# Rework of the kernel's tail: PSUM banks and MLP order in the last super-batch, a three-queue split of its cell moves, and placing its dense features on the Vector engine

A Trainium2 kernel in raw Bass, reviewed for correctness before it was run.

## The reference

~~~python
import numpy as np
import jax
import jax.numpy as jnp
def _softmax(x, axis=-1):
    return jax.nn.softmax(x, axis=axis)
def _gelu(x):
    return jax.nn.gelu(x, approximate=True)
def _silu(x):
    return jax.nn.silu(x)
def _sigmoid(x):
    return jax.nn.sigmoid(x)
def _layernorm(x, axis=-1, eps=1e-05):
    m = jnp.mean(x, axis=axis, keepdims=True)
    v = jnp.var(x, axis=axis, keepdims=True)
    return (x - m) / jnp.sqrt(v + eps)
def _scatter_add(tgt, idx, src, axis=0):
    return tgt.at[idx].add(src)
def _segment_sum(src, seg, n):
    return jax.ops.segment_sum(src, seg, n)
kernel_name = 'mk_dlrm_tower_d1_rec_r8_b14fba'
def setup_inputs(seed: int=0):
    np.random.seed(seed)
    _w = jnp.asarray
    def _rec_inputs():
        import jax
        import jax.numpy as jnp
        _tk = jax.random.key(seed)
        dense_ctx = jax.random.normal(jax.random.fold_in(_tk, 190), (2048, 16), jnp.float32)
        ids = jnp.stack([jax.random.randint(jax.random.fold_in(_tk, 200 + f), (2048,), 0, v, jnp.int32) for f, v in enumerate([12500, 12500, 12500, 1250, 12500, 12500, 12500, 125000, 12500, 1250, 1000, 1000, 1250, 1000, 1250, 1250, 1250, 12500, 1000, 12500, 12500, 125000, 1000, 1250, 1000, 1250, 1000, 1000, 12500, 12500, 1000, 12500])], axis=1)
        tbl_0 = 0.05 * jax.random.normal(jax.random.fold_in(_tk, 500 + 0), (12500, 64), jnp.float32)
        tbl_1 = 0.05 * jax.random.normal(jax.random.fold_in(_tk, 500 + 1), (12500, 64), jnp.float32)
        tbl_2 = 0.05 * jax.random.normal(jax.random.fold_in(_tk, 500 + 2), (12500, 64), jnp.float32)
        tbl_3 = 0.05 * jax.random.normal(jax.random.fold_in(_tk, 500 + 3), (1250, 64), jnp.float32)
        tbl_4 = 0.05 * jax.random.normal(jax.random.fold_in(_tk, 500 + 4), (12500, 64), jnp.float32)
        tbl_5 = 0.05 * jax.random.normal(jax.random.fold_in(_tk, 500 + 5), (12500, 64), jnp.float32)
        tbl_6 = 0.05 * jax.random.normal(jax.random.fold_in(_tk, 500 + 6), (12500, 64), jnp.float32)
        tbl_7 = 0.05 * jax.random.normal(jax.random.fold_in(_tk, 500 + 7), (125000, 64), jnp.float32)
        tbl_8 = 0.05 * jax.random.normal(jax.random.fold_in(_tk, 500 + 8), (12500, 64), jnp.float32)
        tbl_9 = 0.05 * jax.random.normal(jax.random.fold_in(_tk, 500 + 9), (1250, 64), jnp.float32)
        tbl_10 = 0.05 * jax.random.normal(jax.random.fold_in(_tk, 500 + 10), (1000, 64), jnp.float32)
        tbl_11 = 0.05 * jax.random.normal(jax.random.fold_in(_tk, 500 + 11), (1000, 64), jnp.float32)
        tbl_12 = 0.05 * jax.random.normal(jax.random.fold_in(_tk, 500 + 12), (1250, 64), jnp.float32)
        tbl_13 = 0.05 * jax.random.normal(jax.random.fold_in(_tk, 500 + 13), (1000, 64), jnp.float32)
        tbl_14 = 0.05 * jax.random.normal(jax.random.fold_in(_tk, 500 + 14), (1250, 64), jnp.float32)
        tbl_15 = 0.05 * jax.random.normal(jax.random.fold_in(_tk, 500 + 15), (1250, 64), jnp.float32)
        tbl_16 = 0.05 * jax.random.normal(jax.random.fold_in(_tk, 500 + 16), (1250, 64), jnp.float32)
        tbl_17 = 0.05 * jax.random.normal(jax.random.fold_in(_tk, 500 + 17), (12500, 64), jnp.float32)
        tbl_18 = 0.05 * jax.random.normal(jax.random.fold_in(_tk, 500 + 18), (1000, 64), jnp.float32)
        tbl_19 = 0.05 * jax.random.normal(jax.random.fold_in(_tk, 500 + 19), (12500, 64), jnp.float32)
        tbl_20 = 0.05 * jax.random.normal(jax.random.fold_in(_tk, 500 + 20), (12500, 64), jnp.float32)
        tbl_21 = 0.05 * jax.random.normal(jax.random.fold_in(_tk, 500 + 21), (125000, 64), jnp.float32)
        tbl_22 = 0.05 * jax.random.normal(jax.random.fold_in(_tk, 500 + 22), (1000, 64), jnp.float32)
        tbl_23 = 0.05 * jax.random.normal(jax.random.fold_in(_tk, 500 + 23), (1250, 64), jnp.float32)
        tbl_24 = 0.05 * jax.random.normal(jax.random.fold_in(_tk, 500 + 24), (1000, 64), jnp.float32)
        tbl_25 = 0.05 * jax.random.normal(jax.random.fold_in(_tk, 500 + 25), (1250, 64), jnp.float32)
        tbl_26 = 0.05 * jax.random.normal(jax.random.fold_in(_tk, 500 + 26), (1000, 64), jnp.float32)
        tbl_27 = 0.05 * jax.random.normal(jax.random.fold_in(_tk, 500 + 27), (1000, 64), jnp.float32)
        tbl_28 = 0.05 * jax.random.normal(jax.random.fold_in(_tk, 500 + 28), (12500, 64), jnp.float32)
        tbl_29 = 0.05 * jax.random.normal(jax.random.fold_in(_tk, 500 + 29), (12500, 64), jnp.float32)
        tbl_30 = 0.05 * jax.random.normal(jax.random.fold_in(_tk, 500 + 30), (1000, 64), jnp.float32)
        tbl_31 = 0.05 * jax.random.normal(jax.random.fold_in(_tk, 500 + 31), (12500, 64), jnp.float32)
        _rk = jax.random.fold_in(_tk, 7)
        W_top1 = 0.0441942 * jax.random.normal(jax.random.fold_in(_tk, 801), (512, 512), jnp.float32)
        W_top2 = 0.0441942 * jax.random.normal(jax.random.fold_in(_tk, 802), (512, 256), jnp.float32)
        W_top3 = 0.0625 * jax.random.normal(jax.random.fold_in(_tk, 803), (256, 1), jnp.float32)
        b_top1 = jnp.zeros((512,), jnp.float32)
        b_top2 = jnp.zeros((256,), jnp.float32)
        return (dense_ctx, ids, tbl_0, tbl_1, tbl_2, tbl_3, tbl_4, tbl_5, tbl_6, tbl_7, tbl_8, tbl_9, tbl_10, tbl_11, tbl_12, tbl_13, tbl_14, tbl_15, tbl_16, tbl_17, tbl_18, tbl_19, tbl_20, tbl_21, tbl_22, tbl_23, tbl_24, tbl_25, tbl_26, tbl_27, tbl_28, tbl_29, tbl_30, tbl_31, W_top1, b_top1, W_top2, b_top2, W_top3)
    dense_ctx, ids, tbl_0, tbl_1, tbl_2, tbl_3, tbl_4, tbl_5, tbl_6, tbl_7, tbl_8, tbl_9, tbl_10, tbl_11, tbl_12, tbl_13, tbl_14, tbl_15, tbl_16, tbl_17, tbl_18, tbl_19, tbl_20, tbl_21, tbl_22, tbl_23, tbl_24, tbl_25, tbl_26, tbl_27, tbl_28, tbl_29, tbl_30, tbl_31, W_top1, b_top1, W_top2, b_top2, W_top3 = _rec_inputs()
    def _L0_rec_setup():
        import jax, jax.numpy as jnp
        import numpy as np
        NUM_FIELDS = 32
        key = jax.random.key(seed)
        x = jax.random.normal(key, (2048, NUM_FIELDS, 64), dtype=jnp.float32)
        return {'x': x}
    _L0_rec_all = _L0_rec_setup()
    _L0_rec_in = {k: v for k, v in _L0_rec_all.items() if k in ()}
    del _L0_rec_all
    return {'dense_ctx': dense_ctx, 'ids': ids, 'tbl_0': tbl_0, 'tbl_1': tbl_1, 'tbl_2': tbl_2, 'tbl_3': tbl_3, 'tbl_4': tbl_4, 'tbl_5': tbl_5, 'tbl_6': tbl_6, 'tbl_7': tbl_7, 'tbl_8': tbl_8, 'tbl_9': tbl_9, 'tbl_10': tbl_10, 'tbl_11': tbl_11, 'tbl_12': tbl_12, 'tbl_13': tbl_13, 'tbl_14': tbl_14, 'tbl_15': tbl_15, 'tbl_16': tbl_16, 'tbl_17': tbl_17, 'tbl_18': tbl_18, 'tbl_19': tbl_19, 'tbl_20': tbl_20, 'tbl_21': tbl_21, 'tbl_22': tbl_22, 'tbl_23': tbl_23, 'tbl_24': tbl_24, 'tbl_25': tbl_25, 'tbl_26': tbl_26, 'tbl_27': tbl_27, 'tbl_28': tbl_28, 'tbl_29': tbl_29, 'tbl_30': tbl_30, 'tbl_31': tbl_31, 'W_top1': W_top1, 'b_top1': b_top1, 'W_top2': W_top2, 'b_top2': b_top2, 'W_top3': W_top3}
def reference(dense_ctx, ids, tbl_0, tbl_1, tbl_2, tbl_3, tbl_4, tbl_5, tbl_6, tbl_7, tbl_8, tbl_9, tbl_10, tbl_11, tbl_12, tbl_13, tbl_14, tbl_15, tbl_16, tbl_17, tbl_18, tbl_19, tbl_20, tbl_21, tbl_22, tbl_23, tbl_24, tbl_25, tbl_26, tbl_27, tbl_28, tbl_29, tbl_30, tbl_31, W_top1, b_top1, W_top2, b_top2, W_top3):
    import jax
    import jax.numpy as jnp
    def _L0_rec_ref(x):
        import jax, jax.numpy as jnp
        import numpy as np
        NUM_FIELDS = 32
        n = x.shape[1]
        gram = jnp.einsum('bnd,bmd->bnm', x, x)
        rows, cols = jnp.triu_indices(n, k=1)
        inner_product = gram[:, rows, cols][..., None]
        return inner_product
    e = jnp.stack([tbl_0[ids[:, 0]], tbl_1[ids[:, 1]], tbl_2[ids[:, 2]], tbl_3[ids[:, 3]], tbl_4[ids[:, 4]], tbl_5[ids[:, 5]], tbl_6[ids[:, 6]], tbl_7[ids[:, 7]], tbl_8[ids[:, 8]], tbl_9[ids[:, 9]], tbl_10[ids[:, 10]], tbl_11[ids[:, 11]], tbl_12[ids[:, 12]], tbl_13[ids[:, 13]], tbl_14[ids[:, 14]], tbl_15[ids[:, 15]], tbl_16[ids[:, 16]], tbl_17[ids[:, 17]], tbl_18[ids[:, 18]], tbl_19[ids[:, 19]], tbl_20[ids[:, 20]], tbl_21[ids[:, 21]], tbl_22[ids[:, 22]], tbl_23[ids[:, 23]], tbl_24[ids[:, 24]], tbl_25[ids[:, 25]], tbl_26[ids[:, 26]], tbl_27[ids[:, 27]], tbl_28[ids[:, 28]], tbl_29[ids[:, 29]], tbl_30[ids[:, 30]], tbl_31[ids[:, 31]]], axis=1)
    z = _L0_rec_ref(e)
    z = z.reshape(z.shape[0], -1)
    h = jnp.concatenate([z, dense_ctx], axis=1)
    h = jnp.maximum(h @ W_top1 + b_top1, 0.0)
    h = jnp.maximum(h @ W_top2 + b_top2, 0.0)
    y = h @ W_top3
    return y
_drawn_inputs = setup_inputs
def setup_inputs(seed=0):
    import zlib
    import numpy as np
    out = dict(_drawn_inputs(seed))
    spreads = {'b_top1': (0.0, 0.1), 'b_top2': (0.0, 0.1)}
    factors = {}
    for name, (base, spread) in spreads.items():
        noise = np.random.default_rng([zlib.crc32(name.encode()), seed]).standard_normal(out[name].shape)
        drawn = base * np.exp(spread * noise) if base else spread * noise
        out[name] = jnp.asarray(drawn.astype(out[name].dtype))
    for name, factor in factors.items():
        out[name] = (out[name] * factor).astype(out[name].dtype)
    return out
~~~

## The kernel before

This version passed the check below.

~~~python
from contextlib import ExitStack
from itertools import count
import numpy as np
import concourse.bass as bass
from concourse import mybir
BATCH, FIELDS, DIM, DENSE = 2048, 32, 64, 16
HIDDEN1, HIDDEN2 = 512, 256
P = 128
TILES = 2
SUPER = TILES * P
SUPERS = BATCH // SUPER
HALF = FIELDS // 2
QUAD = P // FIELDS
QUADS = SUPER // QUAD
WARM_FIRST, WARM_NEXT, WARM_LAST = 40, 10, 32
SIDE = 2
SLOTS = 8
BATCH_Q = 16
GRAM_BATCHES = QUADS // BATCH_Q
GRAM_IN_SLOT = range(GRAM_BATCHES)
GROUP_F = 4
GROUPS = FIELDS // GROUP_F
CHUNKS = HALF // QUAD
OT1, OT2 = HIDDEN1 // P, HIDDEN2 // P
VOCAB = [12500, 12500, 12500, 1250, 12500, 12500, 12500, 125000, 12500, 1250, 1000, 1000, 1250, 1000, 1250, 1250,
         1250, 12500, 1000, 12500, 12500, 125000, 1000, 1250, 1000, 1250, 1000, 1000, 12500, 12500, 1000, 12500]
LOOKED_UP = sorted(range(FIELDS), key=lambda f: (VOCAB[f], f))[:17]
GATHERED = [f for f in range(FIELDS) if f not in LOOKED_UP]
SLOT_FIELD = LOOKED_UP + GATHERED
UNITS = len(LOOKED_UP)
FIRST_UNITS = 17
GATHERED_FIRST = [sum(slot >= FIRST_UNITS for slot in range(g * GROUP_F, (g + 1) * GROUP_F)) for g in range(GROUPS)]
GATHERS_IN = [sum(slot >= UNITS for slot in range(g * GROUP_F, (g + 1) * GROUP_F)) for g in range(GROUPS)]
TP = 125
SPAN = [VOCAB[f] // TP for f in LOOKED_UP]
SPAN_MAX = max(SPAN)
SPANS = sorted(set(SPAN))
assert all(span % 2 == 0 for span in SPANS)
CODE_AT = {span: sum(SPANS[:n]) for n, span in enumerate(SPANS)}
assert max(VOCAB[f] for f in LOOKED_UP) < 2048
SPAN_AT = [sum(SPAN[:u]) for u in range(UNITS + 1)]
PARTS = 3
RING = 4
FIRST_PIECES = [(0, 4), (4, UNITS)]
PIECE_OF = [p for p, (a, b) in enumerate(FIRST_PIECES) for _ in range(a, b)]
TURN_UNITS = [[]] + [[u] for u in range(GROUPS - 1)]
GRAM_UNITS = [[7, 8], [9, 10], [11, 12], [13, 14], [15, 16]]
assert [u for units in TURN_UNITS + GRAM_UNITS for u in units] == list(range(UNITS))
GRAM_UNITS += [[]] * (SLOTS - len(GRAM_UNITS))
READY_MADE = 3
assert READY_MADE < RING and READY_MADE <= UNITS and not any(GRAM_UNITS[SLOTS - READY_MADE + 1:])
SP_MOVES = 10
PAUSE = 384
MOVES = [(i, jq) for i in range(QUAD) for jq in range(QUAD)]
LAYER1_BEFORE, LAYER2_BEFORE, LAYER3_BEFORE = (4, 5), 6, 7
EMPTY = 2 * GROUPS
GRAM_EMPTY = 2
Y_EMPTY = 2
def slot_meaning():
    pair = {}
    for a in range(FIELDS):
        for b in range(a + 1, FIELDS):
            pair[a, b] = len(pair)
    rows = np.zeros((P, CHUNKS), np.int64)
    second = np.zeros((FIELDS, HALF), np.int32)
    for n in range(FIELDS):
        for j in range(HALF):
            second[n, j] = j <= n if n < HALF else n - HALF < j
            other = HALF + j if second[n, j] else j
            if n == HALF + j:
                row = len(pair) + j
            else:
                row = pair[tuple(sorted((SLOT_FIELD[n], SLOT_FIELD[other])))]
            rows[(j // CHUNKS) * FIELDS + n, j % CHUNKS] = row
    assert sorted(rows.ravel()) == list(range(HIDDEN1))
    return rows, np.tile(second, (QUAD, SIDE))
def build(nc, ids, tables, dense, w1, b1, w2, b2, w3, identity, second, looked_ids, codes, out):
    fp32, i32, bf16, fp16 = mybir.dt.float32, mybir.dt.int32, mybir.dt.bfloat16, mybir.dt.float16
    ALU, ACT, AX = mybir.AluOpType, mybir.ActivationFunctionType, mybir.AxisListType
    ids_v = ids.rearrange("(s t p) f -> s p t f", t=TILES, p=P)
    ctx = ExitStack()
    with ctx:
        def sb(name, shape, dt):
            return ctx.enter_context(nc.sbuf_tensor(name, shape, dt))
        def ps(name, shape, dt):
            return ctx.enter_context(nc.psum_tensor(name, shape, dt))
        def sem(name):
            return ctx.enter_context(nc.semaphore(name))
        index = sb("index", [P, SUPERS, TILES, FIELDS], i32)
        rows = sb("rows", [P, 2, FIELDS, TILES, DIM], fp32)
        emb_t = sb("emb_t", [P, P, FIELDS], fp32)
        folded = sb("folded", [P, 2, SIDE, HALF, QUADS], fp32)
        pairs = sb("pairs", [P, 2, QUAD, CHUNKS, QUADS], fp32)
        h1 = sb("h1", [P, OT1, SUPER], fp32)
        h2 = sb("h2", [P, OT2, SUPER], fp32)
        y = sb("y", [1, BATCH], fp32)
        pause = sb("pause", [P, PAUSE], fp32)
        w1_sb = sb("w1_sb", [P, CHUNKS, HIDDEN1], fp32)
        w2_sb = sb("w2_sb", [P, OT1, HIDDEN2], fp32)
        w3_sb = sb("w3_sb", [P, OT2], fp32)
        b1_sb = sb("b1_sb", [P, OT1], fp32)
        b2_sb = sb("b2_sb", [P, OT2], fp32)
        ident_sb = sb("ident_sb", [P, P], fp32)
        second_sb = sb("second_sb", [P, SIDE * HALF], i32)
        split_sb = sb("split_sb", [TP, SPAN_AT[-1], PARTS, DIM], bf16)
        codes_sb = sb("codes_sb", [TP, sum(SPANS)], fp16)
        codes_wide = sb("codes_wide", [TP, sum(SPANS), SUPER], fp16)
        whole_ids = index[:, 1:].rearrange("p s t f -> p (s t f)")[:, 0:UNITS * BATCH // P]
        half_ids = sb("half_ids", [P, UNITS * BATCH // P], fp16)
        place = sb("place", [TP, 2, UNITS, SUPER], fp16)
        scratch = nc.dram_tensor("ids_scratch", (SUPERS, UNITS, SUPER), fp16)
        onehot = sb("onehot", [TP, RING, SPAN_MAX, SUPER], bf16)
        spare = [(8, emb_t[0:TP].rearrange("p b f -> p (b f)")), (6, folded[0:TP].rearrange("p h i j q -> p (h i j q)")),
                 (3, rows[0:TP, 1, 0:UNITS].rearrange("p u t d -> p (u t d)"))]
        whole = []
        for many, flat in spare:
            first = len(whole)
            for u in range(first, min(first + many, UNITS)):
                whole.append(flat[:, (SPAN_AT[u] - SPAN_AT[first]) * DIM:(SPAN_AT[u + 1] - SPAN_AT[first]) * DIM])
        residue = [h1[0:TP].rearrange("p o b -> p (o b)"), pairs[0:TP, 0].rearrange("p i j q -> p (i j q)")]
        turn_ps = ps("turn_ps", [P, 2, GROUP_F, P], fp32)
        gram_ps = ps("gram_ps", [P, 2, TILES, BATCH_Q // TILES, 2, SIDE * HALF], fp32)
        mlp_ps = ps("mlp_ps", [P, 2, 2, SUPER], fp32)
        turn_bank = [mlp_ps[:, h].rearrange("p a b -> p (a b)").rearrange("p (k b) -> p k b", k=GROUP_F)
                     for h in range(2)] + [turn_ps[:, 0], turn_ps[:, 1]]
        first_index_loaded = sem("first_index_loaded")
        index_loaded = sem("index_loaded")
        rows_landed = [[sem(f"rows_landed_{p}_{g}") for g in range(GROUPS)] for p in range(2)]
        weights_loaded = sem("weights_loaded")
        ident_loaded = sem("ident_loaded")
        second_loaded = sem("second_loaded")
        turned = sem("turned")
        turned_drained = sem("turned_drained")
        turned_by_dve = sem("turned_by_dve")
        gram_ready = sem("gram_ready")
        first_copied = sem("first_copied")
        second_copied = sem("second_copied")
        pairs_moved = sem("pairs_moved")
        moved_by_pool = sem("moved_by_pool")
        dense_placed = [sem("dense_placed_even"), sem("dense_placed_odd")]
        layer1_ready = sem("layer1_ready")
        h1_ready = sem("h1_ready")
        layer2_ready = sem("layer2_ready")
        h2_ready = sem("h2_ready")
        layer3_ready = sem("layer3_ready")
        y_ready = sem("y_ready")
        y_stored = sem("y_stored")
        whole_loaded = [sem(f"whole_loaded_{u}") for u in range(UNITS)]
        codes_loaded = sem("codes_loaded")
        codes_spread = sem("codes_spread")
        whole_ids_loaded = sem("whole_ids_loaded")
        ids_halved = sem("ids_halved")
        scratch_stored = sem("scratch_stored")
        place_first = [sem(f"place_first_{p}") for p in range(len(FIRST_PIECES))]
        place_loaded = [sem("place_loaded_even"), sem("place_loaded_odd")]
        high_split = sem("high_split")
        high_taken = sem("high_taken")
        middle_split = sem("middle_split")
        table_split = sem("table_split")
        onehot_ready = sem("onehot_ready")
        lookup_ready = sem("lookup_ready")
        looked_up = sem("looked_up")
        paused = sem("paused")
        folds_begun = sem("folds_begun")
        grams_begun = sem("grams_begun")
        block = ctx.enter_context(nc.Block())
        ids_v = ids.rearrange("(s t p) f -> s p t f", t=TILES, p=P)
        WEIGHTS = 5
        def move_cells(engine, i, jq, parity):
            return engine.dma_start(pairs[FIELDS * jq:FIELDS * (jq + 1), parity, i],
                                    folded[FIELDS * i:FIELDS * (i + 1), parity, i % SIDE, CHUNKS * jq:CHUNKS * (jq + 1), :])
        @block.sync
        def _(sp):
            sp.dma_start(index[:, 0], ids_v[0]).then_inc(first_index_loaded, 16)
            sp.dma_start(whole_ids, looked_ids).then_inc(whole_ids_loaded, 16)
            sp.dma_start(codes_sb[:], codes).then_inc(codes_loaded, 16)
            sp.dma_start(ident_sb[:], identity).then_inc(ident_loaded, 16)
            for u, f in enumerate(LOOKED_UP):
                sp.dma_start(whole[u], tables[f].rearrange("(p c) d -> p (c d)", p=TP)).then_inc(whole_loaded[u], 16)
            sp.wait_ge(ids_halved, 1)
            sp.dma_start(index[:, 1:], ids_v[1:].rearrange("s p t f -> p s t f")).then_inc(index_loaded, 16)
            sp.dma_start(second_sb[:], second).then_inc(second_loaded, 16)
            for to, of in ((w1_sb, w1), (b1_sb, b1), (w2_sb, w2), (b2_sb, b2), (w3_sb, w3)):
                sp.dma_start(to[:], of).then_inc(weights_loaded, 16)
            def rearrange_pairs(s, parity, own=len(MOVES)):
                sp.wait_ge(second_copied, GRAM_EMPTY + GRAM_BATCHES * (s + 1))
                for i, jq in MOVES[:own]:
                    move_cells(sp, i, jq, parity).then_inc(pairs_moved, 16)
                sp.wait_ge(pairs_moved, 16 * (len(MOVES) * s + own))
                if own < len(MOVES):
                    sp.wait_ge(moved_by_pool, 16 * (len(MOVES) - own))
                for jj in range(CHUNKS):
                    sp.dma_start(pairs[HALF + jj:P:FIELDS + CHUNKS, parity, :, jj, :],
                                 dense[s].rearrange("(a b) (i q) -> b a i q", b=CHUNKS, i=QUAD)[jj]
                                 ).then_inc(dense_placed[parity], 16)
            def refill_place(s, parity, of):
                sp.wait_ge(onehot_ready, FIRST_UNITS + UNITS * (s - 2))
                sp.dma_start(place[:, parity], scratch.ap()[bass.ds(of, 1)].to_broadcast([TP, UNITS, SUPER])
                             ).then_inc(place_loaded[parity], 16)
            sp.wait_ge(scratch_stored, 16)
            sp.dma_start(place[:, 1], scratch.ap()[1:2].to_broadcast([TP, UNITS, SUPER])).then_inc(place_loaded[1], 16)
            with sp.Fori(0, SUPERS // 2 - 1) as pair:
                refill_place(2 * pair + 2, 0, 2 * pair + 2)
                rearrange_pairs(2 * pair, 0)
                refill_place(2 * pair + 3, 1, 2 * pair + 3)
                rearrange_pairs(2 * pair + 1, 1)
            refill_place(SUPERS, 0, SUPERS - 1)
            rearrange_pairs(SUPERS - 2, 0)
            rearrange_pairs(SUPERS - 1, 1, own=SP_MOVES)
            sp.wait_ge(y_ready, Y_EMPTY + SUPERS)
            sp.dma_start(out.rearrange("b o -> o b"), y[:]).then_inc(y_stored, 16)
            sp.wait_ge(y_stored, 16)
        @block.gpsimd
        def _(pool):
            pauses = count()
            def gather(s, begin=UNITS):
                for slot in range(begin, FIELDS):
                    f = SLOT_FIELD[slot]
                    if s >= 2 and (slot == begin or slot % GROUP_F == 0):
                        pool.wait_ge(turned_drained, EMPTY + GROUPS * (s - 2) + slot // GROUP_F + 1)
                    for t in range(TILES):
                        nc.gpsimd.indirect_dma_start(
                            rows[:, s % 2, slot, t, :], None, tables[f][:, :],
                            bass.IndirectOffsetOnAxis(index[:, s, t, f:f + 1], 0),
                        ).then_inc(rows_landed[s % 2][slot // GROUP_F], 16)
                        before = next(pauses)
                        if before:
                            pool.wait_ge(paused, before)
                        nc.gpsimd.memset(pause[:], 0.0).then_inc(paused, 1)
            pool.wait_ge(first_index_loaded, 16)
            gather(0, begin=FIRST_UNITS)
            pool.wait_ge(index_loaded, 16)
            for s in range(1, SUPERS):
                gather(s)
            pool.wait_ge(second_copied, GRAM_EMPTY + GRAM_BATCHES * SUPERS)
            for i, jq in MOVES[SP_MOVES:]:
                move_cells(pool, i, jq, 1).then_inc(moved_by_pool, 16)
        @block.tensor
        def _(pe):
            def transpose_group(s, parity, turn, g, banks):
                if g == 0:
                    pe.wait_ge(looked_up, FIRST_UNITS + UNITS * s)
                if GATHERED_FIRST[g]:
                    more = (1 - parity) * (GATHERED_FIRST[g] - GATHERS_IN[g])
                    pe.wait_ge(rows_landed[parity][g], 16 * TILES * (GATHERS_IN[g] * (turn + 1) + more))
                if g == 1:
                    pe.wait_ge(y_ready, Y_EMPTY + s - 1)
                if g >= banks and banks == 2:
                    pe.wait_ge(turned_drained, EMPTY + GROUPS * s + g - 1)
                elif g >= banks:
                    if g % 2:
                        pe.wait_ge(turned_by_dve, (g - 1) // 2 - 1)
                    else:
                        pe.wait_ge(turned_drained, EMPTY + GROUPS * s + g // 2 - 1)
                for k in range(GROUP_F):
                    last = nc.tensor.transpose(turn_bank[g % banks][:, k, :],
                                               rows[:, parity, GROUP_F * g + k].rearrange("p t d -> p (t d)"), ident_sb[:])
                last.then_inc(turned, 1)
            def look_up(s, u, first=False):
                n = u if first else UNITS * s - (UNITS - FIRST_UNITS) + u
                if first or u >= FIRST_UNITS:
                    pe.wait_ge(table_split, u + 1)
                if u >= 2:
                    pe.wait_ge(looked_up, n - 1)
                pe.wait_ge(onehot_ready, n + 1)
                for t in range(TILES):
                    for c in range(SPAN[u]):
                        last = nc.tensor.matmul(
                            turn_ps[:, u % 2].rearrange("p k b -> p (k b)")[:, t * PARTS * DIM:(t + 1) * PARTS * DIM],
                            onehot[:, u % RING, c, P * t:P * (t + 1)],
                            split_sb[:, SPAN_AT[u] + c].rearrange("p a d -> p (a d)"),
                            start=(c == 0), stop=(c == SPAN[u] - 1))
                last.then_inc(lookup_ready, 1)
            def gram_batch(s, k):
                pe.wait_ge(second_copied, GRAM_EMPTY + GRAM_BATCHES * s + k - 1)
                pe.sem_inc(grams_begun, 1)
                for u in range(BATCH_Q // TILES):
                    for i in range(0, QUAD, SIDE):
                        for t in range(TILES):
                            b = QUAD * (BATCH_Q // TILES * k + u) + i
                            e = emb_t[DIM * t:DIM * (t + 1), b:b + SIDE, :]
                            last = nc.tensor.matmul(
                                gram_ps[FIELDS * i:FIELDS * (i + SIDE), k % 2, t, u].rearrange("p h ij -> p (h ij)"),
                                e.rearrange("p b f -> p (b f)"), e.rearrange("p b (h j) -> p h b j", h=2),
                                start=True, stop=True)
                last.then_inc(gram_ready, 1)
            def layer1_tile(s, o, parity, turn):
                if o == 0:
                    pe.wait_ge(dense_placed[parity], 16 * CHUNKS * (turn + 1))
                if o == OT1 // 2:
                    pe.wait_ge(y_ready, Y_EMPTY + s)
                for jj in range(CHUNKS):
                    last = nc.tensor.matmul(mlp_ps[:, o // 2, o % 2, :], w1_sb[:, jj, P * o:P * (o + 1)],
                                            pairs[:, parity, :, jj, :], start=(jj == 0), stop=(jj == CHUNKS - 1))
                if o % 2:
                    last.then_inc(layer1_ready, 1)
            def layer2(s):
                for o in range(OT2):
                    for k in range(OT1):
                        if o == 0 and k != 1:
                            pe.wait_ge(h1_ready, OT1 * s + max(k + 1, 2))
                        last = nc.tensor.matmul(mlp_ps[:, 0, o, :], w2_sb[:, k, P * o:P * (o + 1)], h1[:, k, :],
                                                start=(k == 0), stop=(k == OT1 - 1))
                last.then_inc(layer2_ready, 1)
            def layer3(s):
                for k in range(OT2):
                    pe.wait_ge(h2_ready, OT2 * s + k + 1)
                    last = nc.tensor.matmul(mlp_ps[0:1, 1, 0, :], w3_sb[:, k:k + 1], h2[:, k, :],
                                            start=(k == 0), stop=(k == OT2 - 1))
                last.then_inc(layer3_ready, 1)
            def stay_warm(products):
                for _ in range(products):
                    nc.tensor.transpose(gram_ps[:, 0, 0].rearrange("p u h ij -> p (u h ij)")[:, 0:P], ident_sb[:], ident_sb[:])
            def step(s, parity, turn, mlp=True, ahead=True):
                for g in range(GROUPS):
                    if ahead:
                        for u in TURN_UNITS[g]:
                            look_up(s + 1, u)
                    if not ahead and g == GROUPS - 1:
                        pe.wait_ge(second_copied, GRAM_EMPTY + GRAM_BATCHES * s)
                        stay_warm(WARM_LAST)
                    transpose_group(s, parity, turn, g, 2 if ahead else 4)
                if not ahead:
                    stay_warm(WARM_NEXT)
                for k in range(SLOTS):
                    if ahead:
                        for u in GRAM_UNITS[k]:
                            look_up(s + 1, u)
                    if k == 0:
                        if ahead:
                            pe.wait_ge(turned_drained, EMPTY + GROUPS * (s + 1))
                        else:
                            pe.wait_ge(turned_drained, EMPTY + GROUPS * s + GROUPS // 2)
                            pe.wait_ge(turned_by_dve, GROUPS // 2)
                    if mlp and k in LAYER1_BEFORE:
                        for o in range(OT1 // 2):
                            layer1_tile(s - 1, OT1 // 2 * LAYER1_BEFORE.index(k) + o, 1 - parity, turn - 1 + parity)
                    if mlp and k == LAYER2_BEFORE:
                        layer2(s - 1)
                    if mlp and k == LAYER3_BEFORE:
                        layer3(s - 1)
                    if k in GRAM_IN_SLOT:
                        gram_batch(s, k)
            pe.wait_ge(ident_loaded, 16)
            for u in range(FIRST_UNITS):
                stay_warm(WARM_FIRST if u == 0 else WARM_NEXT)
                look_up(0, u, first=True)
            step(0, 0, 0, mlp=False)
            pe.wait_ge(weights_loaded, 16 * WEIGHTS)
            with pe.Fori(0, SUPERS // 2 - 1) as pair:
                step(2 * pair + 1, 1, pair)
                step(2 * pair + 2, 0, pair + 1)
            step(SUPERS - 1, 1, SUPERS // 2 - 1, mlp=False, ahead=False)
            for s in (SUPERS - 2, SUPERS - 1):
                for o in range(OT1):
                    layer1_tile(s, o, s % 2, s // 2)
                layer2(s)
                layer3(s)
        def drain_turned(engine, copy, done, s, g, banks):
            engine.wait_ge(turned, GROUPS * s + g + 1)
            copy(emb_t[:, :, GROUP_F * g:GROUP_F * (g + 1)],
                 turn_bank[g % banks].rearrange("p f b -> p b f")).then_inc(done, 1)
        def part(u, which):
            return split_sb[:, SPAN_AT[u]:SPAN_AT[u + 1], which, :]
        def table_rows(u, flat):
            return flat[:, 0:SPAN[u] * DIM].rearrange("p (c d) -> p c d", d=DIM)
        @block.scalar
        def _(act):
            act.sem_inc(turned_drained, EMPTY)
            def layer1_half(s, half):
                act.wait_ge(layer1_ready, 2 * s + half + 1)
                for o in (2 * half, 2 * half + 1):
                    nc.scalar.activation(h1[:, o, :], mlp_ps[:, half, o % 2, :], ACT.Relu,
                                         bias=b1_sb[:, o:o + 1]).then_inc(h1_ready, 1)
            def copy_first(s, k, parity):
                act.wait_ge(gram_ready, GRAM_BATCHES * s + k + 1)
                nc.scalar.copy(
                    folded[:, parity, :, :, BATCH_Q * k:BATCH_Q * (k + 1)].rearrange("p i j (q t) -> p (i j) q t", t=TILES),
                    gram_ps[:, k % 2, :, :, 0, :].rearrange("p t q ij -> p ij q t")).then_inc(first_copied, 1)
            def layer2_drain(s):
                act.wait_ge(layer2_ready, s + 1)
                for o in range(OT2):
                    nc.scalar.activation(h2[:, o, :], mlp_ps[:, 0, o, :], ACT.Relu,
                                         bias=b2_sb[:, o:o + 1]).then_inc(h2_ready, 1)
            def step(s, parity, mlp=True, ahead=True):
                for g in range(0, GROUPS, 1 if ahead else 2):
                    drain_turned(act, nc.scalar.copy, turned_drained, s, g, 2 if ahead else 4)
                for k in range(SLOTS):
                    if mlp and k in LAYER1_BEFORE:
                        layer1_half(s - 1, LAYER1_BEFORE.index(k))
                    if mlp and k == LAYER2_BEFORE:
                        layer2_drain(s - 1)
                    if k in GRAM_IN_SLOT:
                        copy_first(s, k, parity)
            def high(u):
                act.wait_ge(whole_loaded[u], 16)
                nc.scalar.copy(part(u, 0), table_rows(u, whole[u])).then_inc(high_split, 1)
            def middle(u):
                act.wait_ge(high_taken, u + 1)
                nc.scalar.copy(part(u, 1), table_rows(u, residue[u % 2])).then_inc(middle_split, 1)
            act.wait_ge(whole_ids_loaded, 16)
            nc.scalar.copy(half_ids[:], whole_ids).then_inc(ids_halved, 1)
            act.wait_ge(ids_halved, 1)
            act.dma_start(scratch.ap().rearrange("s u q -> (s u q)").rearrange("(p a) -> p a", p=P), half_ids[:]
                          ).then_inc(scratch_stored, 16)
            act.wait_ge(scratch_stored, 16)
            for piece, (a, b) in enumerate(FIRST_PIECES):
                act.dma_start(place[:, 0, a:b], scratch.ap()[0:1, a:b].to_broadcast([TP, b - a, SUPER])
                              ).then_inc(place_first[piece], 16)
            high(0)
            high(1)
            for u in range(UNITS):
                middle(u)
                if u + 2 < UNITS:
                    high(u + 2)
            step(0, 0, mlp=False)
            act.wait_ge(weights_loaded, 16 * WEIGHTS)
            with act.Fori(0, SUPERS // 2 - 1) as pair:
                step(2 * pair + 1, 1)
                step(2 * pair + 2, 0)
            step(SUPERS - 1, 1, mlp=False, ahead=False)
            for s in (SUPERS - 2, SUPERS - 1):
                layer1_half(s, 0)
                layer1_half(s, 1)
                layer2_drain(s)
        @block.vector
        def _(dve):
            dve.sem_inc(second_copied, GRAM_EMPTY)
            dve.sem_inc(y_ready, Y_EMPTY)
            def layer3_drain(s):
                dve.wait_ge(layer3_ready, s + 1)
                nc.vector.tensor_copy(y[:, bass.ds(s * SUPER, SUPER)].rearrange("o (t q i) -> o i q t", i=QUAD, t=TILES),
                                      mlp_ps[0:1, 1, 0, :].rearrange("o (i q t) -> o i q t", i=QUAD, t=TILES)).then_inc(y_ready, 1)
            def fold_second(s, k, parity):
                dve.wait_ge(first_copied, GRAM_BATCHES * s + k + 1)
                dve.sem_inc(folds_begun, 1)
                nc.vector.copy_predicated(
                    folded[:, parity, :, :, BATCH_Q * k:BATCH_Q * (k + 1)].rearrange("p i j (q t) -> p (i j) q t", t=TILES),
                    second_sb[:].unsqueeze(2).unsqueeze(2).to_broadcast([P, SIDE * HALF, BATCH_Q // TILES, TILES]),
                    gram_ps[:, k % 2, :, :, 1, :].rearrange("p t q ij -> p ij q t")).then_inc(second_copied, 1)
            def make_onehot(s, u, parity, first=False, loads=None):
                if first:
                    dve.wait_ge(place_first[PIECE_OF[u]], 16)
                elif u == 0:
                    dve.wait_ge(place_loaded[parity], 16 * loads)
                half = SPAN[u] // 2
                for c in (0, half):
                    code = CODE_AT[SPAN[u]] + c
                    last = nc.vector.tensor_tensor(onehot[:, u % RING, c:c + half, :],
                                                   place[:, parity, u, :].unsqueeze(1).to_broadcast([TP, half, SUPER]),
                                                   codes_wide[:, code:code + half, :], ALU.is_equal)
                last.then_inc(onehot_ready, 1)
            def add_parts(s, u, parity, first=False):
                dve.wait_ge(lookup_ready, (u if first else UNITS * s - (UNITS - FIRST_UNITS) + u) + 1)
                nc.vector.reduce_sum(
                    rows[:, parity, u, :, :],
                    turn_ps[:, u % 2].rearrange("p k b -> p (k b)")[:, 0:TILES * PARTS * DIM]
                    .rearrange("p (t a d) -> p t d a", t=TILES, a=PARTS), AX.X).then_inc(looked_up, 1)
            def follow(s, units, parity):
                for u in units:
                    add_parts(s, u, parity)
                    if u + READY_MADE < UNITS:
                        make_onehot(s, u + READY_MADE, parity)
            def step(s, parity, loads, mlp=True, ahead=True):
                if not ahead:
                    for g in range(1, GROUPS, 2):
                        drain_turned(dve, nc.vector.tensor_copy, turned_by_dve, s, g, 4)
                if ahead:
                    for g in range(GROUPS):
                        follow(s + 1, TURN_UNITS[g], 1 - parity)
                for k in range(SLOTS):
                    if ahead:
                        follow(s + 1, GRAM_UNITS[k], 1 - parity)
                        if k >= SLOTS - READY_MADE:
                            make_onehot(s + 2, k - (SLOTS - READY_MADE), parity, loads=loads)
                    if mlp and k == LAYER3_BEFORE:
                        layer3_drain(s - 1)
                    if k in GRAM_IN_SLOT:
                        fold_second(s, k, parity)
            def take_high(u):
                if u >= 2:
                    dve.wait_ge(table_split, u - 1)
                dve.wait_ge(high_split, u + 1)
                nc.vector.tensor_tensor(table_rows(u, residue[u % 2]), table_rows(u, whole[u]), part(u, 0),
                                        ALU.subtract).then_inc(high_taken, 1)
            def low(u):
                dve.wait_ge(middle_split, u + 1)
                nc.vector.tensor_tensor(part(u, 2), table_rows(u, residue[u % 2]), part(u, 1),
                                        ALU.subtract).then_inc(table_split, 1)
            dve.wait_ge(codes_loaded, 16)
            for span in SPANS:
                at = slice(CODE_AT[span], CODE_AT[span] + span)
                nc.vector.tensor_copy(codes_wide[:, at, :], codes_sb[:, at].unsqueeze(2).to_broadcast([TP, span, SUPER])
                                      ).then_inc(codes_spread, 1)
            dve.wait_ge(codes_spread, len(SPANS))
            take_high(0)
            for u in range(UNITS):
                if RING <= u < FIRST_UNITS:
                    add_parts(0, u - RING, 0, first=True)
                if u < FIRST_UNITS:
                    make_onehot(0, u, 0, first=True)
                if u + 1 < UNITS:
                    take_high(u + 1)
                low(u)
            for u in range(FIRST_UNITS - RING, FIRST_UNITS):
                add_parts(0, u, 0, first=True)
            for u in range(READY_MADE):
                make_onehot(1, u, 1, loads=1)
            dve.wait_ge(second_loaded, 16)
            step(0, 0, 1, mlp=False)
            with dve.Fori(0, SUPERS // 2 - 1) as pair:
                step(2 * pair + 1, 1, pair + 2)
                step(2 * pair + 2, 0, pair + 2)
            step(SUPERS - 1, 1, None, mlp=False, ahead=False)
            layer3_drain(SUPERS - 2)
            layer3_drain(SUPERS - 1)
def kernel(**inputs):
    import concourse.bacc as bacc
    from concourse.bass_utils import run_bass_kernel_spmd
    nc = bacc.Bacc("TRN2", target_bir_lowering=False, num_devices=1)
    arrays = {}
    def given(name, a):
        a = np.ascontiguousarray(a)
        arrays[name] = a
        return nc.dram_tensor(name, a.shape, mybir.dt.from_np(a.dtype), kind="ExternalInput").ap()
    rows, second = slot_meaning()
    x = {k: np.asarray(v) for k, v in inputs.items()}
    ids = given("ids", x["ids"])
    tables = [given(f"tbl_{f}", x[f"tbl_{f}"]) for f in range(FIELDS)]
    dense = given("dense", x["dense_ctx"].reshape(SUPERS, TILES, P // QUAD, QUAD, DENSE).transpose(0, 4, 3, 2, 1)
                  .reshape(SUPERS, DENSE, SUPER))
    w1 = given("w1", x["W_top1"][rows])
    b1 = given("b1", x["b_top1"].reshape(OT1, P).T)
    w2 = given("w2", x["W_top2"].reshape(OT1, P, HIDDEN2).transpose(1, 0, 2))
    b2 = given("b2", x["b_top2"].reshape(OT2, P).T)
    w3 = given("w3", x["W_top3"].reshape(OT2, P).T)
    identity = given("identity", np.eye(P, dtype=np.float32))
    second = given("second", second)
    looked_ids = given("looked_ids", x["ids"][:, LOOKED_UP].reshape(SUPERS, SUPER, UNITS).transpose(0, 2, 1)
                       .reshape(P, UNITS * BATCH // P))
    codes = given("codes", np.concatenate([span * np.arange(TP)[:, None] + np.arange(span) for span in SPANS], axis=1)
                  .astype(np.float16))
    out = nc.dram_tensor("out", (BATCH, 1), mybir.dt.float32, kind="ExternalOutput").ap()
    build(nc, ids, tables, dense, w1, b1, w2, b2, w3, identity, second, looked_ids, codes, out)
    return run_bass_kernel_spmd(nc, [arrays], core_ids=[0]).results[0]["out"]
~~~

## The change

The change shortens the serial tail after the last super-batch. Layer 1 of super-batch 6 now runs inside the last step, in place of warm-up transposes. To make room, the last step's transposes use only the two `turn_ps` banks and leave `mlp_ps` free. The final 16 cell moves are shared among the SP, ACT and Pool queues. The last dense features are loaded early and merged into `pairs` by one predicated copy, which replaces four late DMAs.

~~~diff
--- before.py
+++ after.py
@@ -11,9 +11,9 @@
 SUPERS = BATCH // SUPER
 HALF = FIELDS // 2
 QUAD = P // FIELDS
 QUADS = SUPER // QUAD
-WARM_FIRST, WARM_NEXT, WARM_LAST = 40, 10, 32
+WARM_FIRST, WARM_NEXT = 40, 10
 SIDE = 2
 SLOTS = 8
 BATCH_Q = 16
 GRAM_BATCHES = QUADS // BATCH_Q
@@ -48,9 +48,9 @@
 assert [u for units in TURN_UNITS + GRAM_UNITS for u in units] == list(range(UNITS))
 GRAM_UNITS += [[]] * (SLOTS - len(GRAM_UNITS))
 READY_MADE = 3
 assert READY_MADE < RING and READY_MADE <= UNITS and not any(GRAM_UNITS[SLOTS - READY_MADE + 1:])
-SP_MOVES = 10
+SP_MOVES, ACT_MOVES = 6, 5
 PAUSE = 384
 MOVES = [(i, jq) for i in range(QUAD) for jq in range(QUAD)]
 LAYER1_BEFORE, LAYER2_BEFORE, LAYER3_BEFORE = (4, 5), 6, 7
 EMPTY = 2 * GROUPS
@@ -73,9 +73,9 @@
                 row = pair[tuple(sorted((SLOT_FIELD[n], SLOT_FIELD[other])))]
             rows[(j // CHUNKS) * FIELDS + n, j % CHUNKS] = row
     assert sorted(rows.ravel()) == list(range(HIDDEN1))
     return rows, np.tile(second, (QUAD, SIDE))
-def build(nc, ids, tables, dense, w1, b1, w2, b2, w3, identity, second, looked_ids, codes, out):
+def build(nc, ids, tables, dense, w1, b1, w2, b2, w3, identity, second, dense_cells, looked_ids, codes, out):
     fp32, i32, bf16, fp16 = mybir.dt.float32, mybir.dt.int32, mybir.dt.bfloat16, mybir.dt.float16
     ALU, ACT, AX = mybir.AluOpType, mybir.ActivationFunctionType, mybir.AxisListType
     ids_v = ids.rearrange("(s t p) f -> s p t f", t=TILES, p=P)
     ctx = ExitStack()
@@ -100,8 +100,10 @@
         w3_sb = sb("w3_sb", [P, OT2], fp32)
         b1_sb = sb("b1_sb", [P, OT1], fp32)
         b2_sb = sb("b2_sb", [P, OT2], fp32)
         ident_sb = sb("ident_sb", [P, P], fp32)
+        last_dense = sb("last_dense", [P, QUAD, QUADS], fp32)
+        dense_mask = sb("dense_mask", [P, CHUNKS], i32)
         second_sb = sb("second_sb", [P, SIDE * HALF], i32)
         split_sb = sb("split_sb", [TP, SPAN_AT[-1], PARTS, DIM], bf16)
         codes_sb = sb("codes_sb", [TP, sum(SPANS)], fp16)
         codes_wide = sb("codes_wide", [TP, sum(SPANS), SUPER], fp16)
@@ -120,10 +122,11 @@
         residue = [h1[0:TP].rearrange("p o b -> p (o b)"), pairs[0:TP, 0].rearrange("p i j q -> p (i j q)")]
         turn_ps = ps("turn_ps", [P, 2, GROUP_F, P], fp32)
         gram_ps = ps("gram_ps", [P, 2, TILES, BATCH_Q // TILES, 2, SIDE * HALF], fp32)
         mlp_ps = ps("mlp_ps", [P, 2, 2, SUPER], fp32)
+        last_bank = [turn_ps[:, 0], turn_ps[:, 1]]
         turn_bank = [mlp_ps[:, h].rearrange("p a b -> p (a b)").rearrange("p (k b) -> p k b", k=GROUP_F)
-                     for h in range(2)] + [turn_ps[:, 0], turn_ps[:, 1]]
+                     for h in range(2)]
         first_index_loaded = sem("first_index_loaded")
         index_loaded = sem("index_loaded")
         rows_landed = [[sem(f"rows_landed_{p}_{g}") for g in range(GROUPS)] for p in range(2)]
         weights_loaded = sem("weights_loaded")
@@ -136,8 +139,11 @@
         first_copied = sem("first_copied")
         second_copied = sem("second_copied")
         pairs_moved = sem("pairs_moved")
         moved_by_pool = sem("moved_by_pool")
+        moved_by_act = sem("moved_by_act")
+        last_dense_loaded = sem("last_dense_loaded")
+        last_dense_placed = sem("last_dense_placed")
         dense_placed = [sem("dense_placed_even"), sem("dense_placed_odd")]
         layer1_ready = sem("layer1_ready")
         h1_ready = sem("h1_ready")
         layer2_ready = sem("layer2_ready")
@@ -179,17 +185,22 @@
                 sp.dma_start(whole[u], tables[f].rearrange("(p c) d -> p (c d)", p=TP)).then_inc(whole_loaded[u], 16)
             sp.wait_ge(ids_halved, 1)
             sp.dma_start(index[:, 1:], ids_v[1:].rearrange("s p t f -> p s t f")).then_inc(index_loaded, 16)
             sp.dma_start(second_sb[:], second).then_inc(second_loaded, 16)
+            sp.dma_start(dense_mask[:], dense_cells).then_inc(last_dense_loaded, 16)
+            for jj in range(CHUNKS):
+                sp.dma_start(last_dense[HALF + jj:P:FIELDS + CHUNKS],
+                             dense[SUPERS - 1].rearrange("(a b) (i q) -> b a i q", b=CHUNKS, i=QUAD)[jj]
+                             ).then_inc(last_dense_loaded, 16)
             for to, of in ((w1_sb, w1), (b1_sb, b1), (w2_sb, w2), (b2_sb, b2), (w3_sb, w3)):
                 sp.dma_start(to[:], of).then_inc(weights_loaded, 16)
-            def rearrange_pairs(s, parity, own=len(MOVES)):
+            def rearrange_pairs(s, parity, own=len(MOVES), place_dense=True):
                 sp.wait_ge(second_copied, GRAM_EMPTY + GRAM_BATCHES * (s + 1))
                 for i, jq in MOVES[:own]:
                     move_cells(sp, i, jq, parity).then_inc(pairs_moved, 16)
-                sp.wait_ge(pairs_moved, 16 * (len(MOVES) * s + own))
-                if own < len(MOVES):
-                    sp.wait_ge(moved_by_pool, 16 * (len(MOVES) - own))
+                if not place_dense:
+                    return
+                sp.wait_ge(pairs_moved, 16 * len(MOVES) * (s + 1))
                 for jj in range(CHUNKS):
                     sp.dma_start(pairs[HALF + jj:P:FIELDS + CHUNKS, parity, :, jj, :],
                                  dense[s].rearrange("(a b) (i q) -> b a i q", b=CHUNKS, i=QUAD)[jj]
                                  ).then_inc(dense_placed[parity], 16)
@@ -205,9 +216,9 @@
                 refill_place(2 * pair + 3, 1, 2 * pair + 3)
                 rearrange_pairs(2 * pair + 1, 1)
             refill_place(SUPERS, 0, SUPERS - 1)
             rearrange_pairs(SUPERS - 2, 0)
-            rearrange_pairs(SUPERS - 1, 1, own=SP_MOVES)
+            rearrange_pairs(SUPERS - 1, 1, own=SP_MOVES, place_dense=False)
             sp.wait_ge(y_ready, Y_EMPTY + SUPERS)
             sp.dma_start(out.rearrange("b o -> o b"), y[:]).then_inc(y_stored, 16)
             sp.wait_ge(y_stored, 16)
         @block.gpsimd
@@ -232,9 +243,9 @@
             pool.wait_ge(index_loaded, 16)
             for s in range(1, SUPERS):
                 gather(s)
             pool.wait_ge(second_copied, GRAM_EMPTY + GRAM_BATCHES * SUPERS)
-            for i, jq in MOVES[SP_MOVES:]:
+            for i, jq in MOVES[SP_MOVES + ACT_MOVES:]:
                 move_cells(pool, i, jq, 1).then_inc(moved_by_pool, 16)
         @block.tensor
         def _(pe):
             def transpose_group(s, parity, turn, g, banks):
@@ -244,17 +255,17 @@
                     more = (1 - parity) * (GATHERED_FIRST[g] - GATHERS_IN[g])
                     pe.wait_ge(rows_landed[parity][g], 16 * TILES * (GATHERS_IN[g] * (turn + 1) + more))
                 if g == 1:
                     pe.wait_ge(y_ready, Y_EMPTY + s - 1)
-                if g >= banks and banks == 2:
+                if g >= 2 and banks is turn_bank:
                     pe.wait_ge(turned_drained, EMPTY + GROUPS * s + g - 1)
-                elif g >= banks:
+                elif g >= 2:
                     if g % 2:
-                        pe.wait_ge(turned_by_dve, (g - 1) // 2 - 1)
+                        pe.wait_ge(turned_by_dve, (g - 1) // 2)
                     else:
-                        pe.wait_ge(turned_drained, EMPTY + GROUPS * s + g // 2 - 1)
+                        pe.wait_ge(turned_drained, EMPTY + GROUPS * s + g // 2)
                 for k in range(GROUP_F):
-                    last = nc.tensor.transpose(turn_bank[g % banks][:, k, :],
+                    last = nc.tensor.transpose(banks[g % 2][:, k, :],
                                                rows[:, parity, GROUP_F * g + k].rearrange("p t d -> p (t d)"), ident_sb[:])
                 last.then_inc(turned, 1)
             def look_up(s, u, first=False):
                 n = u if first else UNITS * s - (UNITS - FIRST_UNITS) + u
@@ -284,9 +295,11 @@
                                 e.rearrange("p b f -> p (b f)"), e.rearrange("p b (h j) -> p h b j", h=2),
                                 start=True, stop=True)
                 last.then_inc(gram_ready, 1)
             def layer1_tile(s, o, parity, turn):
-                if o == 0:
+                if o == 0 and turn is None:
+                    pe.wait_ge(last_dense_placed, 1)
+                elif o == 0:
                     pe.wait_ge(dense_placed[parity], 16 * CHUNKS * (turn + 1))
                 if o == OT1 // 2:
                     pe.wait_ge(y_ready, Y_EMPTY + s)
                 for jj in range(CHUNKS):
@@ -316,11 +329,12 @@
                     if ahead:
                         for u in TURN_UNITS[g]:
                             look_up(s + 1, u)
                     if not ahead and g == GROUPS - 1:
+                        for o in range(OT1):
+                            layer1_tile(s - 1, o, 1 - parity, turn - 1 + parity)
                         pe.wait_ge(second_copied, GRAM_EMPTY + GRAM_BATCHES * s)
-                        stay_warm(WARM_LAST)
-                    transpose_group(s, parity, turn, g, 2 if ahead else 4)
+                    transpose_group(s, parity, turn, g, turn_bank if ahead else last_bank)
                 if not ahead:
                     stay_warm(WARM_NEXT)
                 for k in range(SLOTS):
                     if ahead:
@@ -350,17 +364,18 @@
             with pe.Fori(0, SUPERS // 2 - 1) as pair:
                 step(2 * pair + 1, 1, pair)
                 step(2 * pair + 2, 0, pair + 1)
             step(SUPERS - 1, 1, SUPERS // 2 - 1, mlp=False, ahead=False)
-            for s in (SUPERS - 2, SUPERS - 1):
-                for o in range(OT1):
-                    layer1_tile(s, o, s % 2, s // 2)
-                layer2(s)
-                layer3(s)
+            layer2(SUPERS - 2)
+            layer3(SUPERS - 2)
+            for o in range(OT1):
+                layer1_tile(SUPERS - 1, o, 1, None)
+            layer2(SUPERS - 1)
+            layer3(SUPERS - 1)
         def drain_turned(engine, copy, done, s, g, banks):
             engine.wait_ge(turned, GROUPS * s + g + 1)
             copy(emb_t[:, :, GROUP_F * g:GROUP_F * (g + 1)],
-                 turn_bank[g % banks].rearrange("p f b -> p b f")).then_inc(done, 1)
+                 banks[g % 2].rearrange("p f b -> p b f")).then_inc(done, 1)
         def part(u, which):
             return split_sb[:, SPAN_AT[u]:SPAN_AT[u + 1], which, :]
         def table_rows(u, flat):
             return flat[:, 0:SPAN[u] * DIM].rearrange("p (c d) -> p c d", d=DIM)
@@ -383,9 +398,12 @@
                     nc.scalar.activation(h2[:, o, :], mlp_ps[:, 0, o, :], ACT.Relu,
                                          bias=b2_sb[:, o:o + 1]).then_inc(h2_ready, 1)
             def step(s, parity, mlp=True, ahead=True):
                 for g in range(0, GROUPS, 1 if ahead else 2):
-                    drain_turned(act, nc.scalar.copy, turned_drained, s, g, 2 if ahead else 4)
+                    drain_turned(act, nc.scalar.copy, turned_drained, s, g, turn_bank if ahead else last_bank)
+                if not ahead:
+                    layer1_half(s - 1, 0)
+                    layer1_half(s - 1, 1)
                 for k in range(SLOTS):
                     if mlp and k in LAYER1_BEFORE:
                         layer1_half(s - 1, LAYER1_BEFORE.index(k))
                     if mlp and k == LAYER2_BEFORE:
@@ -418,12 +436,15 @@
             with act.Fori(0, SUPERS // 2 - 1) as pair:
                 step(2 * pair + 1, 1)
                 step(2 * pair + 2, 0)
             step(SUPERS - 1, 1, mlp=False, ahead=False)
-            for s in (SUPERS - 2, SUPERS - 1):
-                layer1_half(s, 0)
-                layer1_half(s, 1)
-                layer2_drain(s)
+            act.wait_ge(second_copied, GRAM_EMPTY + GRAM_BATCHES * SUPERS)
+            for i, jq in MOVES[SP_MOVES:SP_MOVES + ACT_MOVES]:
+                move_cells(act, i, jq, 1).then_inc(moved_by_act, 16)
+            layer2_drain(SUPERS - 2)
+            layer1_half(SUPERS - 1, 0)
+            layer1_half(SUPERS - 1, 1)
+            layer2_drain(SUPERS - 1)
         @block.vector
         def _(dve):
             dve.sem_inc(second_copied, GRAM_EMPTY)
             dve.sem_inc(y_ready, Y_EMPTY)
@@ -463,9 +484,9 @@
                         make_onehot(s, u + READY_MADE, parity)
             def step(s, parity, loads, mlp=True, ahead=True):
                 if not ahead:
                     for g in range(1, GROUPS, 2):
-                        drain_turned(dve, nc.vector.tensor_copy, turned_by_dve, s, g, 4)
+                        drain_turned(dve, nc.vector.tensor_copy, turned_by_dve, s, g, last_bank)
                 if ahead:
                     for g in range(GROUPS):
                         follow(s + 1, TURN_UNITS[g], 1 - parity)
                 for k in range(SLOTS):
@@ -511,8 +532,16 @@
             with dve.Fori(0, SUPERS // 2 - 1) as pair:
                 step(2 * pair + 1, 1, pair + 2)
                 step(2 * pair + 2, 0, pair + 2)
             step(SUPERS - 1, 1, None, mlp=False, ahead=False)
+            dve.wait_ge(last_dense_loaded, 16 * (1 + CHUNKS))
+            dve.wait_ge(pairs_moved, 16 * (len(MOVES) * (SUPERS - 1) + SP_MOVES))
+            dve.wait_ge(moved_by_act, 16 * ACT_MOVES)
+            dve.wait_ge(moved_by_pool, 16 * (len(MOVES) - SP_MOVES - ACT_MOVES))
+            nc.vector.copy_predicated(pairs[:, 1].rearrange("p i j q -> p j i q"),
+                                      dense_mask[:].unsqueeze(2).unsqueeze(2).to_broadcast([P, CHUNKS, QUAD, QUADS]),
+                                      last_dense[:].unsqueeze(1).to_broadcast([P, CHUNKS, QUAD, QUADS])
+                                      ).then_inc(last_dense_placed, 1)
             layer3_drain(SUPERS - 2)
             layer3_drain(SUPERS - 1)
 def kernel(**inputs):
     import concourse.bacc as bacc
@@ -535,11 +564,13 @@
     b2 = given("b2", x["b_top2"].reshape(OT2, P).T)
     w3 = given("w3", x["W_top3"].reshape(OT2, P).T)
     identity = given("identity", np.eye(P, dtype=np.float32))
     second = given("second", second)
+    dense_cells = given("dense_cells", np.array([[p % FIELDS == HALF + CHUNKS * (p // FIELDS) + jj for jj in range(CHUNKS)]
+                                                 for p in range(P)]).astype(np.int32))
     looked_ids = given("looked_ids", x["ids"][:, LOOKED_UP].reshape(SUPERS, SUPER, UNITS).transpose(0, 2, 1)
                        .reshape(P, UNITS * BATCH // P))
     codes = given("codes", np.concatenate([span * np.arange(TP)[:, None] + np.arange(span) for span in SPANS], axis=1)
                   .astype(np.float16))
     out = nc.dram_tensor("out", (BATCH, 1), mybir.dt.float32, kind="ExternalOutput").ap()
-    build(nc, ids, tables, dense, w1, b1, w2, b2, w3, identity, second, looked_ids, codes, out)
+    build(nc, ids, tables, dense, w1, b1, w2, b2, w3, identity, second, dense_cells, looked_ids, codes, out)
     return run_bass_kernel_spmd(nc, [arrays], core_ids=[0]).results[0]["out"]
~~~

## The check

The check is the build for the chip, then a run in the instruction-level simulator with its race detector on. The run must end, and the outputs must be finite and agree with the reference within bounds. The ways it can end:

A. it passes
B. a data race: two accesses to the same memory (SBUF, PSUM or DRAM) that nothing orders, a PSUM bank conflict among them
C. a semaphore race: a wait that different increments can meet, or an increment or clear that is not ordered with a wait and can change what the wait sees
D. deadlock or hang: instructions wait on each other for ever, whether the build finds the cycle, the simulator stops, or the run times out
E. NaN or inf turns up in an output or on the way
F. wrong values: finite, but they differ from the reference by more than the check allows
G. a read of memory that was never written or still holds another tile's data, or an access out of bounds
H. the build refuses the kernel: no space, an operand or instruction that the hardware rules do not allow, or a check of the builder such as low-precision accumulation
I. the chip stops the program with an error

## The review, before the run

The values below are for the last step: s = 7, parity 1, turn 3, `GRAM_BATCHES` = 4.

**Transpose banks.** Groups 0 and 1 write `turn_ps`, last read by `add_parts(7, 15)` and `add_parts(7, 16)`. The g = 0 wait on `looked_up` is 17 + 17·7 = 136, which is every lookup, so both banks are free.
- Even groups wait `turned_drained` at 72 + g//2. ACT makes it 73, 74 and 75 after groups 0, 2 and 4, so groups 2, 4 and 6 each wait for the previous user of their bank.
- Odd groups wait `turned_by_dve` at 1, 2, 3 for g = 3, 5, 7, which are the drains of groups 1, 3, 5.
- `banks is turn_bank` compares the same list object, so the earlier steps keep their old waits.

**Layer 1 of super-batch 6 before group 7.**
- It waits `dense_placed[0]` at 16·4·4 = 256, the full count from s = 0, 2, 4, 6.
- Bank 0 of `mlp_ps` is free because `layer3(5)` waited on both h2 drains. Bank 1 waits `y_ready` ≥ 8, which is `layer3_drain(5)`.
- The `h1` overwrite is safe: `layer1_ready` 13 and 14 come after `layer2(5)` in PE order.
- ACT drains groups 0, 2, 4, 6 before `layer1_half(6, …)`, and PE needs none of those halves before group 7. SP's `rearrange_pairs(6, 0)` needs only `second_copied` ≥ 30. No cycle appears.

**Later layers.** `layer2(6)` waits `h1_ready` 26 to 28, so both `mlp_ps` banks are drained first. `layer1_tile(7)` follows `layer3(6)`, which waited `h2_ready` 14. Its o = 2 waits `y_ready` ≥ 9, from `layer3_drain(6)`. DVE's predicated copy sits before that drain but does not depend on layer 2 or 3 of super-batches 6 and 7.

**Warm-up transposes.** The remaining `stay_warm(WARM_NEXT)` writes `gram_ps` after `second_copied` ≥ 30, so all folds of s = 6 are done.

**Moves.** The split is 6 SP, 5 ACT and 5 Pool, with disjoint destinations `(i, jq)`. Each queue waits `second_copied` ≥ 34 before reading `folded`. DVE waits `pairs_moved` 16·(112 + 6) = 1888, `moved_by_act` 80 and `moved_by_pool` 80. All are full totals, so no partial set of DMA increments can satisfy them.

**Dense merge.** `last_dense_loaded` receives 5·16 = 80 and is waited at `16 * (1 + CHUNKS)`. The mask selects p = 36a + 16 + jj in column jj, the same rows as `HALF + jj:P:FIELDS + CHUNKS`. Viewing `pairs` as `p j i q` against `last_dense` broadcast over j gives the cells the old DMAs wrote. Operands are fp32 with an int32 mask, start at partition 0 and use three free dimensions, as `fold_second` already does for its PSUM source. `last_dense_placed` reaches PE after every move, so PE is ordered behind all three queues.

**Space.** Per partition the SBUF total rises from about 210,750 to about 211,810 bytes. The Trainium skill's SBUF page gives about 208 KiB (212,992) usable, so it fits with roughly 1.1 KiB left. PSUM stays at eight banks, and three semaphores are added to well under 100.

**Least trusted place.** `last_dense` has 128 partitions but DMAs write only 16 of them. The predicated copy reads all 128, so 112 partitions supply NaN in the simulator. The mask is zero on every one of them. On the 16 written partitions, all `QUAD * QUADS` values are present. A select keeps the old `pairs` value, so its result is finite. It fails only if the simulator tests source operands for NaN, or blends arithmetically. Nothing in the code clears the tensor first, so this stays the main residual risk.

**Numerics.** The arithmetic is unchanged; only order and placement move.

A 66%, B 4%, C 2%, D 3%, E 13%, F 2%, G 5%, H 4%, I 1%.

Forecast: A

## The result

The version read memory that it had not written, or went out of bounds.

~~~text
RuntimeError: Attempt to read data for sbuf tensor last_dense (id: 21) accessed memory that's partially uninitialized
~~~

## The repair

A later version passed the same check. Against the failing version:

~~~diff
--- before.py
+++ after.py
@@ -141,6 +141,7 @@
         pairs_moved = sem("pairs_moved")
         moved_by_pool = sem("moved_by_pool")
         moved_by_act = sem("moved_by_act")
+        last_dense_cleared = sem("last_dense_cleared")
         last_dense_loaded = sem("last_dense_loaded")
         last_dense_placed = sem("last_dense_placed")
         dense_placed = [sem("dense_placed_even"), sem("dense_placed_odd")]
@@ -187,6 +188,7 @@
             sp.dma_start(index[:, 1:], ids_v[1:].rearrange("s p t f -> p s t f")).then_inc(index_loaded, 16)
             sp.dma_start(second_sb[:], second).then_inc(second_loaded, 16)
             sp.dma_start(dense_mask[:], dense_cells).then_inc(last_dense_loaded, 16)
+            sp.wait_ge(last_dense_cleared, 1)
             for jj in range(CHUNKS):
                 sp.dma_start(last_dense[HALF + jj:P:FIELDS + CHUNKS],
                              dense[SUPERS - 1].rearrange("(a b) (i q) -> b a i q", b=CHUNKS, i=QUAD)[jj]
@@ -508,6 +510,7 @@
                 dve.wait_ge(middle_split, u + 1)
                 nc.vector.tensor_tensor(part(u, 2), table_rows(u, residue[u % 2]), part(u, 1),
                                         ALU.subtract).then_inc(table_split, 1)
+            nc.vector.memset(last_dense[:], 0.0).then_inc(last_dense_cleared, 1)
             dve.wait_ge(codes_loaded, 16)
             for span in SPANS:
                 at = slice(CODE_AT[span], CODE_AT[span] + span)
~~~

## Which parts matter

Each of these was run through the same check:

- only the part of the repair at lines 144 to 144 (from `last_dense_loaded = sem("last_dense_loaded")`) of the failing version: read memory that it had not written, or went out of bounds, as before
- the repair without its part at lines 190 to 190 (from `for jj in range(CHUNKS):`) of the failing version: failed with a data race ("RaceCondition: Single-core race (core 0) / WRITE(last_dense) without proper synchronization with prior op WRITE(last_dense) which is DVE instruction #1, but this WRITE is only synchronized with DVE instructions through #0. The current op is SDMA packets on HWDGE queue of SP (qSPDynamicHW) engines 0,1,2,3 (#24 on engine 0). / Prior Instruction I-4392 : DVE Memset out=[dt.float32@last_dense_set:[[256, 128], [1, 256]]] mode=Const constant=0  update:S[last_dense_cleared]++1")
- the repair without its part at lines 511 to 511 (from `dve.wait_ge(codes_loaded, 16)`) of the failing version: deadlocked ("DeadlockException: Deadlock detected! / simulate(): machine quiescent with 57 timeline(s) still parked — deadlock: /   core 0 I-2041: parked on DeviceAcquire { device: Engine { engine: PE, component: WAIT_STAGE }, role: OTHER, parts: DeviceParts { mask: 65535, mode: 0 } }")

## Why

**The fault.** `last_dense` is declared with `sb("last_dense", [P, QUAD, QUADS], fp32)`, which is 128 partitions of 4 · 64 = 256 fp32 values. Its only writers are the four SP DMAs to `last_dense[HALF + jj:P:FIELDS + CHUNKS]`. With `HALF` 16, `CHUNKS` 4 and a step of 36, they reach partitions 16, 52, 88 and 124 for jj = 0, and the same four plus 1, 2 and 3 for the other jj. That is 16 partitions, each written over its full 256 values. The other 112 are never written.

The only reader is the predicated copy on the Vector engine. Its source is `last_dense[:].unsqueeze(1).to_broadcast([P, CHUNKS, QUAD, QUADS])`, which covers all 128 partitions. The mask `dense_mask` is set in 16 partitions only, one column in each, and they are the 16 that were loaded. The mask decides what is stored in `pairs`. It does not narrow the operand that is read.

The waits in front of the copy are complete: `last_dense_loaded` reaches 16 · 5 = 80. So the loaded rows are there when the copy runs, and the simulator still finds 112 rows without data. The message names `last_dense` and says "partially uninitialized", which fits 16 written partitions out of 128. It names no instruction, but no other line reads this tensor.

The version before had no such read. It moved the dense rows by DMA straight into `pairs`, touching only the rows it wrote.

**The repair.** It has three parts, and the runs show that the memset and the wait are both needed; the declaration is what they name.
- `nc.vector.memset(last_dense[:], 0.0)` writes all 128 partitions. This is the part that removes the fault. With only the semaphore declared, the check failed as before.
- `sp.wait_ge(last_dense_cleared, 1)` orders the DMAs behind the memset. Without it the run stopped on a race between two writes of `last_dense`, the memset and the SP DMA. If the memset landed second, it would zero the dense features.
- The declaration of `last_dense_cleared` carries that order and does nothing else.

Without the memset and its increment, the run deadlocked. The waiter is SP, at the new wait. In code order that wait stands before SP's dense DMAs, its weight DMAs and its first load of `place[:, 1]`. No increment of `last_dense_cleared` is left anywhere, so there is no holder that could release it. From the code, DVE would then stall in `make_onehot(1, 0, 1, loads=1)` on `place_loaded[1]`, and PE behind DVE. The printed line shows only a parked PE instruction, so this chain is read from the code.

The full repair adds no cycle. The memset stands before DVE's first wait, `dve.wait_ge(codes_loaded, 16)`, and waits for nothing. The copy is ordered behind the memset through the DMAs and `last_dense_loaded`.

**Cure or silence.** The read of unwritten memory is really gone. The zeros themselves do not reach the result, because the mask is zero in every partition that keeps them.

The bank swap, the earlier layer 1 and the three-way split of moves are untouched by the repair and passed with it.

**Not settled.** No run shows what the predicated copy would have stored had the read been allowed. Clearing the tensor on another engine, or loading a full 128-partition array from DRAM, was not run.

## On a chip

Probably only the checker objects: on a chip the 112 unwritten partitions would hold leftover bytes, and the mask selects none of them, so `pairs` should keep its values. This rests on the code, which already uses the same predicated copy as a select in `fold_second`; nothing shown ran the failing version on a chip.

## The review in hindsight

The review found the cause and then chose another letter. It stated that "`last_dense` has 128 partitions but DMAs write only 16 of them" and that "The predicated copy reads all 128", and that nothing in the code clears the tensor first.

The step that went wrong is "It fails only if the simulator tests source operands for NaN, or blends arithmetically." That assumed an unwritten source can do harm only through its values. The check also refuses the read itself, whatever becomes of the data. Of the risk it saw, the review put 13% on E and 5% on G.

The code was enough to decide this: the operand is `last_dense[:]` with no partition slice, no line but the four DMAs writes the tensor, and a mask is a separate operand. The comparison with `fold_second` supported the form of the operands, not the coverage of the source. Its source, `gram_ps`, is fully written by the Gram products, so its passing said nothing about a partly written source.

The other findings, on banks, counts of moves, dense rows and space, agree with the repaired version's pass.

## What to carry to other kernels

A predicated copy was checked for its whole source operand, whatever the mask selects. When a change stages sparse rows in a new tensor and merges them under a mask, compare the set of partitions written with the set the operand names, and treat any partition that is named but not written as a read of unwritten memory. If a clear is added to fill the gap, it is a second writer: order the loads behind it with a semaphore, as the race in the run without that wait shows.
